# A change to a kernel

A Trainium2 kernel in raw Bass. Each change is traced through the code before it is run; then its result is given, and at the end why.

## The inputs

The reference program's inputs, by name, type and shape:

~~~text
x: float32 [16, 512, 512]
cond_2048: float32 [16, 1024]
mask_BxS_ik0: int32 [16, 512]
mask_BxSx1_fk1: float32 [16, 512, 1]
L0_cond_norm_scale: float32 [512]
L0_cond_norm_bias: float32 [512]
L0_cond_Wq: float32 [512, 512]
L0_cond_bq: float32 [512]
L0_cond_Wk: float32 [512, 512]
L0_cond_bk: float32 [512]
L0_cond_Wv: float32 [512, 512]
L0_cond_bv: float32 [512]
L0_cond_film_emb_W: float32 [1024, 1024]
L0_cond_film_emb_b: float32 [1024]
L0_cond_film_norm_scale: float32 [512]
L0_cond_film_norm_bias: float32 [512]
L0_cond_film_out_W: float32 [512, 512]
L0_cond_film_out_b: float32 [512]
L1_cond_ln_w: float32 [512]
L1_cond_ln_b: float32 [512]
L1_cond_Wq: float32 [512, 512]
L1_cond_bq: float32 [512]
L1_cond_Wk: float32 [512, 512]
L1_cond_bk: float32 [512]
L1_cond_Wv: float32 [512, 512]
L1_cond_bv: float32 [512]
L1_cond_W_emb: float32 [1024, 1024]
L1_cond_b_emb: float32 [1024]
L1_cond_ln2_w: float32 [512]
L1_cond_ln2_b: float32 [512]
L1_cond_W_out: float32 [512, 512]
L1_cond_b_out: float32 [512]
~~~

## The kernel

This version passes the check below. Parts that the changes do not touch are left out, as marked.

~~~python
from contextlib import ExitStack
import concourse.bass as bass
from concourse import mybir
F32, F16, BF16, I32 = mybir.dt.float32, mybir.dt.float16, mybir.dt.bfloat16, mybir.dt.int32
ALU = mybir.AluOpType
ACT = mybir.ActivationFunctionType
AX = mybir.AxisListType
P = 128
B, T, D, E = 16, 512, 512, 1024
NT, NC, NE = T // P, D // P, E // P
HEADS = (16, 8)
EPS = 1e-5
# ... lines 13 to 17 left out
HI, LO = 0, 1
# ... lines 19 to 21 left out
PROJ, TR, TAIL = 0, 3, 5
def build(nc, x, cond, mask0, mask1, w, vec, out):
    with ExitStack() as ctx:
        def sb(name, shape, dt):
            return ctx.enter_context(nc.sbuf_tensor(name, shape, dt))
        def sem(name):
            return ctx.enter_context(nc.semaphore(name))
# ... lines 29 to 35 stand in the diff
        Ks = sb("Ks", [P, 2, NT, D], F16)
        Vs = sb("Vs", [P, 2, NT, D], F16)
        qT = sb("qT", [P, 2, NC, T], F16)
        hT = sb("hT", [P, 2, NC, T], F16)
        af = sb("af", [P, D], F32)
        As = sb("As", [P, 2, D], F16)
# ... lines 42 to 48 stand in the diff
        ident = sb("ident", [P, P], F32)
        rows = sb("rows", [2 * NV, P], F32)
        cols = sb("cols", [P, 2 * NV], F32)
        embT = sb("embT", [P, NE, B], F32)
        tab = [sb(f"tab{L}", [P, B, 12], F32) for L in range(2)]
# ... lines 54 to 69 left out
        xbs = sb("xbs", [P, NT, 6], F32)
        xmv = sb("xmv", [P, NT, 2], F32)
        xvar = sb("xvar", [P, NT], F32)
        xr_std = sb("xr_std", [P, NT], F32)
# ... lines 74 to 77 left out
        ynb = sb("ynb", [P, NT], F32)
        mhalf = sb("mhalf", [P, NT], F32)
        ps = ctx.enter_context(nc.psum_tensor("ps", [P, 8, 512], F32))
        AM, AR, S, INV = 0, 6, 12, 18
        CK, CQ, CV, CO, EPSY = 24, 25, 26, 27, 28
        TMP = 30
        FILM, VAL = 4, 5
        def raw(m):
            return wsp[1][:, m].rearrange("p a k n -> p (a k n)").bitcast(F32).rearrange("p (k n) -> p k n", k=NC)
        stage = (xr[1][:, :, :], xin[1][:, :, :])
        def wraw(L, m):
            return raw(m) if L == 0 else stage[m % 2]
        def quarter(i):
            return stage[i % 2].rearrange("p t n -> p (t n)").rearrange("p (k n) -> p k n", k=NE)
# ... lines 92 to 98 stand in the diff
        dve_prep = sem("dve_prep")
        pe_xt, pe_k, pe_q, pe_v, pe_kt, pe_qt = (sem(f"pe_{n}") for n in ("xt", "k", "q", "v", "kt", "qt"))
        pe_at, pe_y, pe_yt, pe_o = (sem(f"pe_{n}") for n in ("at", "y", "yt", "o"))
        act_xhi, act_kf, act_ke, act_khi, act_qe, act_qhi, act_vhi = (sem(f"act_{n}") for n in ("xhi", "kf", "ke", "khi", "qe", "qhi", "vhi"))
        act_ahi, act_yh, act_th, act_hhi = (sem(f"act_{n}") for n in ("ahi", "yh", "th", "hhi"))
        dve_xst, dve_xag, dve_xvar, dve_xh, dve_xlo = (sem(f"dve_{n}") for n in ("xst", "xag", "xvar", "xh", "xlo"))
        dve_kmax, dve_ksum, dve_klo, dve_kb, dve_kb1 = (sem(f"dve_{n}") for n in ("kmax", "ksum", "klo", "kb", "kb1"))
# ... lines 106 to 114 stand in the diff
            return ap.rearrange("p (h e) -> p h e", h=HEADS[L])
        def per_head(ap, L):
            return ap[:, 0:HEADS[L]].rearrange("p (h e) -> p h e", e=1).to_broadcast((P, HEADS[L], D // HEADS[L]))
        x_rows = x.rearrange("b (t p) d -> b p t d", p=P)
        out_rows = out.rearrange("b (t p) d -> b p t d", p=P)
        def reused(u, n):
            return not (isinstance(u, int) and u < n)
        def count(eng, n):
            return n if isinstance(n, int) else eng.snap(eng.to_reg(n))
# ... lines 124 to 130 stand in the diff
                r = NV * L
                for name, n in (("g", 4), ("lnb", 4), ("fs", 4), ("fb", 4), ("bk", 4), ("be", 8)):
                    sp.dma_start(rows[r:r + n, :], vec[L][name].rearrange("(r p) -> r p", p=P)).then_inc(s_rows, 16)
                    r += n
            for m in range(4):
                sp.dma_start(raw(m), w[0][m].rearrange("(k p) n -> p k n", p=P)).then_inc(s_w0[m], 16)
                if m == 0:
                    sp.dma_start(vtmp[0:B, 0, :].bitcast(I32), mask0).then_inc(s_small, 16)
# ... lines 139 to 184 left out
            def store(b, u):
                for t in range(NT):
# ... lines 187 to 193 stand in the diff
                load_mask(2 * i + 2, 1, i, i + 2)
                store(i - 1, 2 * i)
# ... lines 196 to 203 stand in the diff
                return nc.gpsimd.tensor_tensor(o, a, b, op)
            pool.memset(ident[:, :], 0.0).then_inc(pool_const, 1)
# ... lines 206 to 226 left out
            def mask_add(u, L):
# ... lines 228 to 230 left out
                if L == 0:
                    pool.tensor_scalar(madd[:, :], madd[:, :].bitcast(I32), 1.0, MASKED, ALU.is_equal, ALU.mult).then_inc(pool_madd, 1)
                else:
                    pool.tensor_scalar(madd[:, :], madd[:, :], 1.0, 1.0e6, ALU.subtract, ALU.mult).then_inc(pool_madd, 1)
            def x_std(u):
                pool.wait_ge(dve_xvar, u + 1)
                tt(xr_std[:, :], xvar[:, :], mhalf[:, :], ALU.pow).then_inc(pool_xstd, 1)
# ... lines 238 to 244 stand in the diff
                u_is_0 = Bu is None
                v = u - 1
                def key_mask(c):
                    pool.wait_ge(act_kf, 4 * u + c + 1)
                    if c == 0:
                        pool.wait_ge(pool_madd, u + 1)
                    tt(kf[:, c, :], kf[:, c, :], madd[:, :], ALU.add).then_inc(pool_km, 1)
                def key_norm(c):
# ... lines 253 to 256 left out
                    pool.tensor_scalar(kf[:, c, :], kf[:, c, :], rk[:, c:c + 1], PS, ALU.mult, ALU.mult).then_inc(pool_kn, 1)
                def query_shift(t):
                    pool.wait_ge(dve_qmax, 4 * u + t + 1)
                    tt(heads(qf[:, t, :], A[0]), heads(qf[:, t, :], A[0]), per_head(nqmax[:, t], A[0]), ALU.add).then_inc(pool_qs, 1)
                def query_norm(t):
# ... lines 262 to 267 stand in the diff
                if A:
                    if u_is_0:
# ... lines 270 to 276 left out
                if Bu:
                    pool.wait_ge(dve_film, Bu[0] + 1)
                    if reused(u, 2):
                        pool.wait_ge(dve_z, 4 * v)
                    pool.tensor_copy(ghs[:, :], tab[Bu[0]][:, bass.ds(Bu[1], 1), 4:12].rearrange("p a c -> p (a c)")).then_inc(pool_gh, 1)
                if A:
                    if A[0] == 0:
                        pool.wait_ge(s_x, 16 * (A[1] + 1))
                    if reused(u, 2) and not late:
# ... lines 286 to 314 stand in the diff
                    query_norm(0)
                    query_shift(2)
# ... lines 317 to 337 stand in the diff
                step(2 * i, (1, i - 1), (0, i), (0, i + 1))
                step(2 * i + 1, (0, i + 1), (1, i - 1), (1, i))
            step(30, (1, 14), (0, 15), None)
            prepare(31, 1, 15)
            step(31, (1, 15), (1, 14), None)
            step(32, None, (1, 15), None)
        @block.scalar
        def _(act):
            def split_weights(L, ms):
                for m in ms:
# ... lines 348 to 351 left out
                    for k in range(NC):
                        last = nc.scalar.activation(wsp[L][:, m, HI, k, :], wraw(L, m)[:, k, :], ACT.Copy, scale=gs[:, m, k:k + 1])
                    last.then_inc(act_whi, 1)
            def prepare(u):
                for j in range(NC):
                    act.wait_ge(pe_xt, 4 * u + j + 1)
                    if j == 0 and reused(u, 1):
                        act.wait_ge(pe_v, 4 * u)
                    nc.scalar.activation(xT[:, HI, j, :], ps[:, TR + j % 2, :], ACT.Copy).then_inc(act_xhi, 1)
            def step(u, A, Bu, N, between=None):
                v = u - 1
                def keys(c):
# ... lines 364 to 370 left out
                    bias = kbias if A[0] == 0 else bkp[:, 1]
                    nc.scalar.activation(kf[:, c, :], ps[:, PROJ + c % 3, :], ACT.Identity, bias=bias[:, c:c + 1],
                                         scale=c1(A[0], CK)).then_inc(act_kf, 1)
                def key_exp(c):
                    act.wait_ge(dve_kmax, 4 * u + c + 1)
                    nc.scalar.activation(kf[:, c, :], kf[:, c, :], ACT.Exp, bias=nkmax[:, c:c + 1],
# ... lines 377 to 385 stand in the diff
                    nc.scalar.activation(qf[:, t, :], qf[:, t, :], ACT.Exp).then_inc(act_qe, 1)
                def tanh(c):
# ... lines 388 to 408 stand in the diff
                    if c == 0 and Bu:
                        act.wait_ge(pe_y, 4 * u)
                    nc.scalar.activation(qT[:, HI, c, :], ps[:, TR + c % 2, :], ACT.Copy, scale=PS).then_inc(act_qhi, 1)
                if A:
                    keys(0)
                if Bu:
                    act.wait_ge(dve_af, v + 1)
                    if reused(u, 2):
# ... lines 417 to 475 stand in the diff
                step(2 * i, (1, i - 1), (0, i), (0, i + 1))
                step(2 * i + 1, (0, i + 1), (1, i - 1), (1, i))
            step(30, (1, 14), (0, 15), None)
            prepare(31)
            step(31, (1, 15), (1, 14), None)
            step(32, None, (1, 15), None)
        @block.vector
        def _(dve):
            ts, stt, tt = nc.vector.tensor_scalar, nc.vector.scalar_tensor_tensor, nc.vector.tensor_tensor
            steps = [0]
            def link(ins):
                steps[0] += 1
                ins.then_inc(dve_pro, 1)
                dve.wait_ge(dve_pro, steps[0])
# ... lines 490 to 540 left out
            def film(L):
# ... lines 542 to 556 left out
                gain, shift = tab[L][:, :, 4:8], tab[L][:, :, 8:12]
                link(stt(a, gain, -1.0, gain, ALU.mult, ALU.max))
                link(stt(b, shift, -1.0, shift, ALU.mult, ALU.max))
                link(ts(film_t[:, 1, :, :], film_t[:, 1, :, :], 2.0, None, ALU.mult))
                link(stt(film_t[:, 0, :, :], film_t[:, 0, :, :], 2.0 * ROOT, film_t[:, 1, :, :], ALU.mult, ALU.add))
# ... lines 562 to 587 stand in the diff
            def all_masked(u, b):
                dve.wait_ge(pool_madd, u + 1)
                nc.vector.reduce_max(nan0[:, 0:1], madd[:, :], AX.X).then_inc(dve_kb1, 1)
                dve.wait_ge(dve_kb1, 2 * b + 1)
                ts(nan0[:, 1:2], nan0[:, 0:1], 10.0, 0.0, ALU.mult, ALU.mult).then_inc(dve_kb1, 1)
                dve.wait_ge(dve_kb1, 2 * b + 2)
# ... lines 594 to 601 stand in the diff
                    nc.vector.bn_stats(ybs[:, t, :], ps[:, TAIL + (1 + t) % 3, :]).then_inc(dve_yst, 1)
                    n = count(dve, 4 * v + t + 1)
                    dve.wait_ge(s_rows, 16 * 12)
                    dve.wait_ge(dve_yst, n)
                    nc.vector.bn_aggr(ymv[:, t, :], ybs[:, t, :]).then_inc(dve_yag, 1)
                    dve.wait_ge(dve_yag, 4 * v + t + 1)
                    ts(yvar[:, t:t + 1], ymv[:, t, 1:2], c1(Bu[0], EPSY), None, ALU.add).then_inc(dve_yvar, 1)
                def y_shift(t):
                    dve.wait_ge(pool_ystd, 4 * v + t + 1)
                    stt(ynb[:, t:t + 1], ymv[:, t, 0:1], -1.0, yr_std[:, t:t + 1], ALU.mult, ALU.mult).then_inc(dve_ynb, 1)
                def query(t):
                    dve.wait_ge(pe_q, 4 * u + t + 1)
                    if t == 0 and Bu:
                        dve.wait_ge(pe_qt, 4 * u)
                    stt(qf[:, t, :], ps[:, PROJ + (4 + t) % 3, :], c1(A[0], CQ), bc[A[0]][:, 0, :], ALU.mult, ALU.add).then_inc(dve_q, 1)
                    dve.wait_ge(dve_q, 4 * u + t + 1)
                    nc.vector.reduce_max(nqmax[:, t, 0:HEADS[A[0]]], heads(qf[:, t, :], A[0]), AX.X, negate=True).then_inc(dve_qmax, 1)
                def query_sum(t):
                    dve.wait_ge(act_qe, 4 * u + t + 1)
                    h = HEADS[A[0]]
                    nc.vector.reduce_sum(qsum[:, t, 0:h], heads(qf[:, t, :], A[0]), AX.X).then_inc(dve_qs, 1)
                    dve.wait_ge(dve_qs, 4 * u + t + 1)
                    nc.vector.reciprocal(rq[:, t, 0:h], qsum[:, t, 0:h]).then_inc(dve_rq, 1)
                def film_in(c):
                    dve.wait_ge(pe_yt, 4 * v + c + 1)
# ... lines 627 to 640 stand in the diff
                        dve.wait_ge(dve_vlo, 4 * u + t - 1)
                    stt(vtmp[:, t % 2, :], ps[:, PROJ + (8 + t) % 3, :], c1(A[0], CV), bc[A[0]][:, 1, :], ALU.mult, ALU.add).then_inc(dve_v, 1)
                def v_lo(t):
                    dve.wait_ge(act_vhi, 4 * u + t + 1)
                    stt(Vs[:, LO, t, :], vtmp[:, t % 2, :], vms[:, t:t + 1], Vs[:, HI, t, :], ALU.mult, ALU.subtract).then_inc(dve_vlo, 1)
                def k_lo(t):
                    dve.wait_ge(act_khi, 4 * u + t + 1)
                    stt(Ks[:, LO, t, :], ps[:, TR + t % 2, :], 1.0, Ks[:, HI, t, :], ALU.mult, ALU.subtract).then_inc(dve_klo, 1)
                def q_lo(c):
                    dve.wait_ge(act_qhi, 4 * u + c + 1)
                    stt(qT[:, LO, c, :], ps[:, TR + c % 2, :], PS, qT[:, HI, c, :], ALU.mult, ALU.subtract).then_inc(dve_qlo, 1)
                def output(t):
                    dve.wait_ge(pe_o, 4 * v + t + 1)
                    L, b = Bu
                    if t == 0:
# ... lines 656 to 762 stand in the diff
                    x_lo(u, j)
            dve.wait_ge(s_small, 48)
            link(ts(vtmp[0:B, 0, :], vtmp[0:B, 0, :].bitcast(I32), 1.0, -1.0, ALU.is_equal, ALU.mult))
            zc, tc = z[0:B, :, :].rearrange("p a n -> p (a n)"), th[0:B, :, :].rearrange("p a n -> p (a n)")
# ... lines 767 to 777 left out
            def norm_vectors(L):
# ... lines 779 to 782 left out
                nc.vector.tensor_copy(c1(L, TMP + 4), gabs[:, 0:1]).then_inc(dve_bias, 1)
# ... lines 784 to 786 left out
                film(1)
            norm_vectors(0)
# ... lines 789 to 797 stand in the diff
                step(2 * i, (1, i - 1), (0, i), (0, i + 1))
                step(2 * i + 1, (0, i + 1), (1, i - 1), (1, i))
            step(30, (1, 14), (0, 15), None)
            prepare(31, 1, 15)
            step(31, (1, 15), (1, 14), None)
            step(32, None, (1, 15), None)
        @block.tensor
# ... lines 805 to 812 stand in the diff
                if j == 0:
                    pe.wait_ge(dve_xh, 4 * u + 4)
# ... lines 815 to 823 stand in the diff
                    if L == 0:
                        pe.wait_ge(s_w0[m], 16)
# ... lines 826 to 828 left out
                    W = wraw(L, m)
                    if m == WK:
                        for c in range(NC):
                            for k in range(NC):
                                last = mm(ps[:, TAIL, c:c + 1], W[:, k, P * c:P * c + P], af[:, P * k:P * k + 1],
                                          start=(k == 0), stop=(k == NC - 1))
                    else:
                        for k in range(NC):
                            last = mm(ps[:, TAIL + m, :], af[:, P * k:P * k + P], W[:, k, :], start=(k == 0), stop=(k == NC - 1))
# ... lines 838 to 848 left out
            def step(u, A, Bu, N, between=None):
# ... lines 850 to 857 left out
                def keys(c):
# ... lines 859 to 866 left out
                    W = wsp[A[0]][:, WK]
                    product(PROJ + c % 3, lambda a, k: W[:, a, k, P * c:P * c + P], lambda b, k: xT[:, b, k, :]).then_inc(pe_k, 1)
                def queries(t):
                    if t < 3:
                        pe.wait_ge(act_kf, 4 * u + t + 2)
                    else:
                        pe.wait_ge(dve_q, 4 * u + 1)
                    if t == 0:
                        pe.wait_ge(dve_wlo, 4 * A[0] + 2)
                    W = wsp[A[0]][:, WQ]
                    product(PROJ + (4 + t) % 3, lambda a, k: xT[:, a, k, P * t:P * t + P], lambda b, k: W[:, b, k, :]).then_inc(pe_q, 1)
                def values(t):
                    if t < 3:
                        pe.wait_ge(dve_q, 4 * u + t + 2)
                    else:
                        pe.wait_ge(dve_v, 4 * u + 1)
                    if t == 0:
                        pe.wait_ge(dve_wlo, 4 * A[0] + 3)
                    W = wsp[A[0]][:, WV]
                    product(PROJ + (8 + t) % 3, lambda a, k: xT[:, a, k, P * t:P * t + P], lambda b, k: W[:, b, k, :]).then_inc(pe_v, 1)
                def attention():
# ... lines 888 to 892 left out
                    for c in range(NC):
                        n = 0
                        for a, b in PRODUCTS:
                            for t in range(NT):
                                last = mm(ps[:, TAIL, P * c:P * c + P], st[:, a, t, P * c:P * c + P], mv[:, b, t, P * c:P * c + P],
# ... lines 898 to 900 left out
                def ys(t):
# ... lines 902 to 909 left out
                    for c in range(NC):
                        for n, (a, b) in enumerate(PRODUCTS):
                            last = mm(ps[:, TAIL + (1 + t) % 3, P * c:P * c + P], qT[:, a, c, P * t:P * t + P], As[:, b, P * c:P * c + P],
                                      start=(n == 0), stop=(n == 2))
                    last.then_inc(pe_y, 1)
                def y_transpose(c):
# ... lines 916 to 926 stand in the diff
                        pe.wait_ge(pool_kn, 4 * u + 4)
                    if t >= 2:
                        pe.wait_ge(dve_klo, 4 * u + t - 1)
                    elif Bu:
                        pe.wait_ge(dve_z, 4 * v + 3 + t)
                    for c in range(NC):
                        last = nc.tensor.transpose(ps[:, TR + t % 2, P * c:P * c + P], kf[:, c, P * t:P * t + P], ident[:, :])
                    last.then_inc(pe_kt, 1)
                def q_transpose(c):
                    if c == 0:
# ... lines 937 to 944 stand in the diff
                        last = nc.tensor.transpose(ps[:, TR + c % 2, P * t:P * t + P], qf[:, t, P * c:P * c + P], ident[:, :])
# ... lines 946 to 952 stand in the diff
                    else:
                        pe.wait_ge(dve_o, 4 * v + 1)
                    W = wsp[Bu[0]][:, WO]
                    product(TAIL + (5 + t) % 3, lambda a, k: hT[:, a, k, P * t:P * t + P], lambda b, k: W[:, b, k, :]).then_inc(pe_o, 1)
# ... lines 957 to 972 left out
                if A:
                    queries(0)
                if Bu:
                    ys(3)
# ... lines 977 to 1011 stand in the diff
            pe.wait_ge(dve_pro, 4)
            for k in range(NE):
                nc.tensor.transpose(ps[:, TR + 1, B * k:B * k + B], z[0:B, k // 4, P * (k % 4):P * (k % 4) + P], ident[0:B, 0:B])
            for L in range(2):
                for t in range(NT):
                    c = (NE + NT * L + t) * B
                    last = nc.tensor.transpose(ps[:, TR + 1, c:c + B], vtmp[0:B, L, P * t:P * t + P], ident[0:B, 0:B])
            last.then_inc(pe_pro, 1)
# ... lines 1020 to 1027 stand in the diff
                bias(1)
                film(1)
                pe.wait_ge(dve_film, 2)
            step(1, (0, 1), (0, 0), None, between=second_layer)
# ... lines 1032 to 1065 left out
~~~

## The check

Each version is built for the chip and then run in the instruction-level simulator with its race detector on. The run must end, and the outputs must be finite and agree with the reference within bounds. A version can fail by a data race, a semaphore race, a deadlock, NaN or inf, wrong values, a read of memory that it has not written, or a refusal by the build. The simulator fills memory that was never written with NaN and refuses most reads of bytes that still belong to an earlier tile.

## Change 1, to the kernel above

~~~diff
--- before.py
+++ after.py
@@ -29,7 +29,8 @@
         wsp = [sb(f"wsp{L}", [P, 4, 2, NC, D], F16) for L in range(2)]
         xin = [sb(f"xin{L}", [P, NT, D], F32) for L in range(2)]
         xr = [sb(f"xr{L}", [P, NT, D], F32) for L in range(2)]
-        nrm = sb("nrm", [P, NT, D], F32)
+        xh = sb("xh", [P, NT, D], F32)
+        yh = sb("yh", [P, NT, D], F32)
         xT = sb("xT", [P, 2, NC, T], F16)
         kf = sb("kf", [P, NC, T], F32)
         qf = sb("qf", [P, NT, D], F32)
@@ -42,7 +43,6 @@
         vtmp = sb("vtmp", [P, 2, D], F32)
         z = sb("z", [P, 2, T], F32)
         th = sb("th", [P, 2, T], F32)
-        ost = sb("ost", [P, 2, D], F32)
         madd = sb("madd", [P, T], F32)
         bc = [sb(f"bc{L}", [P, 3, D], F32) for L in range(2)]
         diag = [sb(f"diag{L}", [P, D], BF16) for L in range(2)]
@@ -92,7 +92,7 @@
         s_x, s_rows, s_bc, s_small, s_mask, s_zero = sem("s_x"), sem("s_rows"), sem("s_bc"), sem("s_small"), sem("s_mask"), sem("s_zero")
         s_w0 = [sem(f"s_w0_{m}") for m in range(4)]
         s_stage = [sem("s_stageA"), sem("s_stageB")]
-        s_store = [sem("s_store0"), sem("s_store1")]
+        s_store = [sem(f"s_store{t}") for t in range(NT)]
         pool_const, dve_pro, act_pro, pool_pro, pe_pro = sem("pool_const"), sem("dve_pro"), sem("act_pro"), sem("pool_pro"), sem("pe_pro")
         pe_bias, pe_film, act_whi, dve_wlo, dve_film = sem("pe_bias"), sem("pe_film"), sem("act_whi"), sem("dve_wlo"), sem("dve_film")
         dve_am, pool_am, dve_scale, dve_bias = sem("dve_am"), sem("pool_am"), sem("dve_scale"), sem("dve_bias")
@@ -106,9 +106,9 @@
         dve_q, dve_qmax, dve_qs, dve_rq, dve_qlo = (sem(f"dve_{n}") for n in ("q", "qmax", "qs", "rq", "qlo"))
         dve_v, dve_vlo, dve_af, dve_alo = (sem(f"dve_{n}") for n in ("v", "vlo", "af", "alo"))
         dve_yst, dve_yag, dve_yvar, dve_ynb = (sem(f"dve_{n}") for n in ("yst", "yag", "yvar", "ynb"))
-        dve_z, dve_h, dve_hlo, dve_o = (sem(f"dve_{n}") for n in ("z", "h", "hlo", "o"))
-        pool_vm, pool_gh, pool_km, pool_kn, pool_qs, pool_qn, pool_xr, pool_xstd, pool_ystd, pool_madd = (
-            sem(f"pool_{n}") for n in ("vm", "gh", "km", "kn", "qs", "qn", "xr", "xstd", "ystd", "madd"))
+        dve_z, dve_h, dve_o = (sem(f"dve_{n}") for n in ("z", "h", "o"))
+        pool_vm, pool_gh, pool_km, pool_kn, pool_qs, pool_qn, pool_xr, pool_xstd, pool_ystd, pool_madd, pool_hlo = (
+            sem(f"pool_{n}") for n in ("vm", "gh", "km", "kn", "qs", "qn", "xr", "xstd", "ystd", "madd", "hlo"))
         def c1(L, j):
             return sc[L][:, j:j + 1]
         def heads(ap, L):
@@ -124,7 +124,7 @@
         block = ctx.enter_context(nc.Block())
         @block.sync
         def _(sp):
-            for t in range(2):
+            for t in range(NT):
                 sp.sem_inc(s_store[t], 16)
             sp.dma_start(xin[0][:, :, :], x_rows[0]).then_inc(s_x, 16)
             for L in range(2):
@@ -187,7 +187,7 @@
                     n = count(sp, 4 * u + t + 1)
                     sp.wait_ge(s_rows, 16 * 12)
                     sp.wait_ge(dve_o, n)
-                    sp.dma_start(out_rows[b][:, t, :], ost[:, t % 2, :]).then_inc(s_store[t % 2], 16)
+                    sp.dma_start(out_rows[b][:, t, :], xr[1][:, t, :]).then_inc(s_store[t], 16)
             with sp.Fori(1, B - 1) as i:
                 load_x(i + 1, 2 * i - 1)
                 load_mask(2 * i + 1, 0, i + 1, i + 1)
@@ -196,8 +196,8 @@
             load_mask(31, 1, 15, 16)
             store(14, 30)
             store(15, 31)
-            for t in range(2):
-                sp.wait_ge(s_store[t], 16 * (2 * B + 1))
+            for t in range(NT):
+                sp.wait_ge(s_store[t], 16 * (B + 1))
         @block.gpsimd
         def _(pool):
             def tt(o, a, b, op):
@@ -238,7 +238,9 @@
             def prepare(u, L, b):
                 x_std(u)
                 mask_add(u, L)
-            def residual(u, L, t):
+            def residual(u, L, b, t):
+                if L == 1:
+                    pool.wait_ge(s_store[t], 16 * (b + 1))
                 tt(xr[L][:, t, :], xin[L][:, t, :], bc[L][:, 2, :], ALU.add).then_inc(pool_xr, 1)
             def step(u, A, Bu, N, between=None):
                 late = Bu is not None and A is not None and A[0] == Bu[0]
@@ -262,6 +264,9 @@
                     pool.wait_ge(dve_rq, 4 * u + t + 1)
                     pool.wait_ge(act_qe, 4 * u + t + 1)
                     tt(heads(qf[:, t, :], A[0]), heads(qf[:, t, :], A[0]), per_head(rq[:, t], A[0]), ALU.mult).then_inc(pool_qn, 1)
+                def h_lo(c):
+                    pool.wait_ge(act_hhi, 4 * v + c + 1)
+                    tt(hT[:, LO, c, :], z[:, c % 2, :], hT[:, HI, c, :], ALU.subtract).then_inc(pool_hlo, 1)
                 def y_std(t):
                     pool.wait_ge(dve_yvar, 4 * v + t + 1)
                     tt(yr_std[:, t:t + 1], yvar[:, t:t + 1], mhalf[:, 0:1], ALU.pow).then_inc(pool_ystd, 1)
@@ -286,29 +291,31 @@
                         pool.wait_ge(dve_o, 4 * v)
                     key_mask(0)
                     if not late:
-                        residual(u, A[0], 0)
-                        residual(u, A[0], 1)
+                        residual(u, *A, 0)
+                        residual(u, *A, 1)
                     key_mask(1)
                 if Bu:
                     y_std(0)
                 if A:
                     if not late:
-                        residual(u, A[0], 2)
+                        residual(u, *A, 2)
                     key_mask(2)
                 if Bu:
                     y_std(1)
                 if A:
+                    if N:
+                        x_std(u + 1)
+                    key_mask(3)
+                if Bu:
+                    y_std(2)
+                if A:
                     if not late:
-                        residual(u, A[0], 3)
-                    key_mask(3)
-                if Bu:
-                    y_std(2)
-                if A:
+                        residual(u, *A, 3)
+                if Bu:
+                    y_std(3)
+                if A:
+                    query_shift(0)
                     key_norm(0)
-                if Bu:
-                    y_std(3)
-                if A:
-                    query_shift(0)
                     key_norm(1)
                     query_shift(1)
                     key_norm(2)
@@ -317,21 +324,29 @@
                     key_norm(3)
                     query_norm(1)
                     query_shift(3)
+                if Bu:
+                    h_lo(0)
+                    h_lo(1)
+                if A:
                     query_norm(2)
                     query_norm(3)
+                if Bu:
+                    h_lo(2)
+                    h_lo(3)
+                if A:
                     if N:
                         mask_add(u + 1, N[0])
-                        x_std(u + 1)
                     if between:
                         between()
                     if late:
                         pool.wait_ge(dve_o, 4 * u)
                         for t in range(NT):
-                            residual(u, A[0], t)
+                            residual(u, *A, t)
             prepare(0, 0, 0)
             bounds(0, (0, 1, 2))
-            step(0, (0, 0), None, (0, 1))
+            step(0, (0, 0), None, None)
             bounds(0, (3, 4))
+            prepare(1, 0, 1)
             step(1, (0, 1), (0, 0), None, between=lambda: bounds(1, (0, 1, 2, 3, 4)))
             prepare(2, 1, 0)
             with pool.Fori(1, B - 1) as i:
@@ -377,9 +392,9 @@
                                          accum_out=ksum[:, c:c + 1]).then_inc(act_ke, 1)
                 def y_norm(t):
                     act.wait_ge(dve_ynb, 4 * v + t + 1)
-                    if t == 0:
-                        act.wait_ge(pe_xt, 4 * v + 4 + (4 if A else 0))
-                    nc.scalar.activation(nrm[:, t, :], ps[:, TAIL + (1 + t) % 3, :], ACT.Identity, bias=ynb[:, t:t + 1],
+                    if t == 0 and reused(u, 2):
+                        act.wait_ge(pe_yt, 4 * v)
+                    nc.scalar.activation(yh[:, t, :], ps[:, TAIL + (1 + t) % 3, :], ACT.Identity, bias=ynb[:, t:t + 1],
                                          scale=yr_std[:, t:t + 1]).then_inc(act_yh, 1)
                 def query_exp(t):
                     act.wait_ge(pool_qs, 4 * u + t + 1)
@@ -388,21 +403,21 @@
                     act.wait_ge(dve_z, 4 * v + c + 1)
                     if c >= 2 or reused(u, 2):
                         act.wait_ge(dve_h, 4 * v + c - 1)
-                    nc.scalar.activation(th[:, c % 2, :], z[:, c % 2, :], ACT.Tanh).then_inc(act_th, 1)
+                    nc.scalar.activation(th[:, c % 2, :], z[:, c % 2, :], ACT.Tanh, scale=c1(Bu[0], INV + FILM)).then_inc(act_th, 1)
                 def h_hi(c):
                     act.wait_ge(dve_h, 4 * v + c + 1)
                     if c == 0 and reused(u, 2):
                         act.wait_ge(pe_o, 4 * v)
-                    nc.scalar.activation(hT[:, HI, c, :], z[:, c % 2, :], ACT.Copy, scale=c1(Bu[0], S + FILM)).then_inc(act_hhi, 1)
+                    nc.scalar.activation(hT[:, HI, c, :], z[:, c % 2, :], ACT.Copy).then_inc(act_hhi, 1)
                 def k_hi(t):
                     act.wait_ge(pe_kt, 4 * u + t + 1)
-                    if t == 0 and Bu:
-                        act.wait_ge(pe_at, u)
                     nc.scalar.activation(Ks[:, HI, t, :], ps[:, TR + t % 2, :], ACT.Copy).then_inc(act_khi, 1)
                 def v_hi(t):
                     act.wait_ge(dve_v, 4 * u + t + 1)
                     if t == 0:
                         act.wait_ge(pool_vm, u + 1)
+                        if Bu:
+                            act.wait_ge(pe_at, u)
                     nc.scalar.activation(Vs[:, HI, t, :], vtmp[:, t % 2, :], ACT.Copy, scale=vms[:, t:t + 1]).then_inc(act_vhi, 1)
                 def q_hi(c):
                     act.wait_ge(pe_qt, 4 * u + c + 1)
@@ -417,59 +432,65 @@
                         act.wait_ge(pe_y, 4 * v)
                     nc.scalar.activation(As[:, HI, :], af[:, :], ACT.Copy).then_inc(act_ahi, 1)
                 if A:
+                    key_exp(0)
                     keys(1)
-                    key_exp(0)
+                    key_exp(1)
                     keys(2)
-                    key_exp(1)
                 if Bu:
                     y_norm(0)
                 if A:
+                    key_exp(2)
                     keys(3)
-                    key_exp(2)
                 if Bu:
                     y_norm(1)
+                    y_norm(2)
                 if A:
                     key_exp(3)
-                if Bu:
-                    y_norm(2)
-                if A:
                     query_exp(0)
                 if Bu:
                     y_norm(3)
                 if A:
                     query_exp(1)
+                    query_exp(2)
                 if Bu:
                     tanh(0)
                     tanh(1)
+                if A:
+                    query_exp(3)
+                if Bu:
                     h_hi(0)
-                if A:
-                    query_exp(2)
-                if Bu:
+                    h_hi(1)
                     tanh(2)
-                    h_hi(1)
-                if A:
-                    query_exp(3)
-                if Bu:
                     tanh(3)
+                if A:
+                    v_hi(0)
+                if Bu:
                     h_hi(2)
                     h_hi(3)
                 if A:
-                    for t in range(NT):
-                        k_hi(t)
-                        v_hi(t)
+                    k_hi(0)
+                    k_hi(1)
+                    v_hi(1)
+                    k_hi(2)
+                    k_hi(3)
+                    v_hi(2)
+                    q_hi(0)
+                    q_hi(1)
+                    v_hi(3)
                     if between:
                         between()
+                    q_hi(2)
+                    q_hi(3)
                     if N:
                         prepare(u + 1)
-                    for c in range(NC):
-                        q_hi(c)
             act.wait_ge(dve_pro, 2)
             nc.scalar.activation(th[0:B, :, :].rearrange("p a n -> p (a n)"), z[0:B, :, :].rearrange("p a n -> p (a n)"),
                                  ACT.Tanh).then_inc(act_pro, 1)
             prepare(0)
             split_weights(0, (WK, WQ, WV))
-            step(0, (0, 0), None, (0, 1))
+            step(0, (0, 0), None, None)
             split_weights(0, (WO,))
+            prepare(1)
             step(1, (0, 1), (0, 0), None, between=lambda: split_weights(1, (WK, WQ, WV, WO)))
             prepare(2)
             with act.Fori(1, B - 1) as i:
@@ -562,26 +583,24 @@
                 nc.vector.reduce_max(c1(L, AM + FILM), film_t[:, 0, :, :].rearrange("p c b -> p (c b)"), AX.X).then_inc(dve_am, 1)
                 dve.wait_ge(pool_am, 5 * L + 5)
                 power(L, c1(L, AR + FILM), FILM)
+                link(ts(tab[L][:, :, 4:12], tab[L][:, :, 4:12], c1(L, S + FILM), None, ALU.mult))
                 tt(c1(L, CO), c1(L, INV + WO), c1(L, INV + FILM), ALU.mult).then_inc(dve_film, 1)
                 dve.wait_ge(dve_film, L + 1)
-            def x_stats(u, L, b):
-                if L == 0:
+            def x_stats(u, L, b, t):
+                if L == 0 and t == 0:
                     dve.wait_ge(s_x, 16 * (b + 1))
+                nc.vector.bn_stats(xbs[:, t, :], xin[L][:, t, :]).then_inc(dve_xst, 1)
+            def x_mean(u):
                 for t in range(NT):
-                    nc.vector.bn_stats(xbs[:, t, :], xin[L][:, t, :]).then_inc(dve_xst, 1)
-                for t in range(NT):
-                    n = count(dve, 4 * u + t + 1)
-                    dve.wait_ge(s_rows, 16 * 12)
-                    dve.wait_ge(dve_xst, n)
                     nc.vector.bn_aggr(xmv[:, t, :], xbs[:, t, :]).then_inc(dve_xag, 1)
                 dve.wait_ge(dve_xag, 4 * u + 4)
                 ts(xvar[:, :], xmv[:, :, 1], EPS, XS ** -2, ALU.add, ALU.mult).then_inc(dve_xvar, 1)
             def x_norm(u, L, t):
                 if t == 0:
                     dve.wait_ge(pool_xstd, u + 1)
-                    if reused(u, 2):
-                        dve.wait_ge(pe_yt, 4 * u - 4)
-                ts(nrm[:, t, :], xin[L][:, t, :], xmv[:, t, 0:1], xr_std[:, t:t + 1], ALU.subtract, ALU.mult).then_inc(dve_xh, 1)
+                    if reused(u, 1):
+                        dve.wait_ge(pe_xt, 4 * u)
+                ts(xh[:, t, :], xin[L][:, t, :], xmv[:, t, 0:1], xr_std[:, t:t + 1], ALU.subtract, ALU.mult).then_inc(dve_xh, 1)
             def x_lo(u, j):
                 dve.wait_ge(act_xhi, 4 * u + j + 1)
                 stt(xT[:, LO, j, :], ps[:, TR + j % 2, :], 1.0, xT[:, HI, j, :], ALU.mult, ALU.subtract).then_inc(dve_xlo, 1)
@@ -594,8 +613,10 @@
                 ts(kbias[:, :], bkp[:, 0, :], nan0[:, 1:2], None, ALU.add).then_inc(dve_kb, 1)
             def step(u, A, Bu, N, between=None):
                 v = u - 1
-                def key_max(c):
+                def key_max(c, stats=False):
                     dve.wait_ge(pool_km, 4 * u + c + 1)
+                    if stats:
+                        dve.wait_ge(dve_xst, 4 * u + 8)
                     nc.vector.reduce_max(nkmax[:, c:c + 1], kf[:, c, :], AX.X, negate=True).then_inc(dve_kmax, 1)
                 def y_stats(t):
                     dve.wait_ge(pe_y, 4 * v + t + 1)
@@ -627,14 +648,11 @@
                     if c == 0:
                         dve.wait_ge(pool_gh, v + 1)
                     if c >= 2 or reused(u, 2):
-                        dve.wait_ge(dve_hlo, 4 * v + c - 1)
+                        dve.wait_ge(pool_hlo, 4 * v + c - 1)
                     ts(z[:, c % 2, :], ps[:, TR + c % 2, :], ghs[:, c:c + 1], ghs[:, 4 + c:5 + c], ALU.mult, ALU.add).then_inc(dve_z, 1)
                 def silu(c):
                     dve.wait_ge(act_th, 4 * v + c + 1)
                     stt(z[:, c % 2, :], th[:, c % 2, :], 1.0, z[:, c % 2, :], ALU.add, ALU.mult).then_inc(dve_h, 1)
-                def h_lo(c):
-                    dve.wait_ge(act_hhi, 4 * v + c + 1)
-                    stt(hT[:, LO, c, :], z[:, c % 2, :], c1(Bu[0], S + FILM), hT[:, HI, c, :], ALU.mult, ALU.subtract).then_inc(dve_hlo, 1)
                 def value(t):
                     dve.wait_ge(pe_v, 4 * u + t + 1)
                     if t >= 2 or Bu:
@@ -656,107 +674,123 @@
                         dve.wait_ge(pool_xr, 4 * u + 4 if L == 0 and A and A[0] == 1 else 4 * v + 4)
                         if L == 0 and isinstance(u, int) and u == 1:
                             dve.wait_ge(pe_film, 8)
-                    if L == 0:
-                        dst = xin[1][:, t, :]
-                    else:
-                        dve.wait_ge(s_store[t % 2], 16 * (2 * b + t // 2 + 1))
-                        dst = ost[:, t % 2, :]
-                    stt(dst, ps[:, TAIL + (5 + t) % 3, :], c1(L, CO), xr[L][:, t, :], ALU.mult, ALU.add).then_inc(dve_o, 1)
+                    dst = xin[1] if L == 0 else xr[1]
+                    stt(dst[:, t, :], ps[:, TAIL + (5 + t) % 3, :], c1(L, CO), xr[L][:, t, :], ALU.mult, ALU.add).then_inc(dve_o, 1)
+                if A:
+                    key_max(0)
                 if Bu:
                     dve.wait_ge(pe_at, v + 1)
                     if reused(u, 2):
                         dve.wait_ge(dve_alo, v)
                     stt(af[:, :], ps[:, TAIL, :], 1.0 / PS, diag[Bu[0]][:, :], ALU.mult, ALU.mult).then_inc(dve_af, 1)
-                if A:
-                    key_max(0)
-                if Bu:
                     dve.wait_ge(act_ahi, v + 1)
                     tt(As[:, LO, :], af[:, :], As[:, HI, :], ALU.subtract).then_inc(dve_alo, 1)
-                if A:
+                if N:
+                    x_stats(u + 1, *N, 0)
+                if Bu:
+                    y_stats(0)
+                if A:
+                    if N:
+                        x_stats(u + 1, *N, 1)
                     key_max(1)
                 if Bu:
-                    y_stats(0)
-                if A:
-                    key_max(2)
-                if Bu:
                     y_shift(0)
+                if N:
+                    x_stats(u + 1, *N, 2)
+                    x_stats(u + 1, *N, 3)
+                if Bu:
                     y_stats(1)
                 if A:
-                    key_max(3)
+                    key_max(2, stats=bool(N))
+                if N:
+                    x_mean(u + 1)
                 if Bu:
                     y_shift(1)
                     y_stats(2)
                 if A:
+                    key_max(3)
+                if Bu:
+                    y_shift(2)
+                if N:
+                    x_norm(u + 1, N[0], 0)
+                    x_norm(u + 1, N[0], 1)
+                if A:
                     query(0)
                 if Bu:
-                    y_shift(2)
                     y_stats(3)
                 if A:
                     dve.wait_ge(act_ke, 4 * u + 4)
                     nc.vector.reciprocal(rk[:, :], ksum[:, :]).then_inc(dve_ksum, 1)
+                if N:
+                    x_norm(u + 1, N[0], 2)
                 if Bu:
                     y_shift(3)
+                if N:
+                    x_norm(u + 1, N[0], 3)
                 if A:
                     query(1)
                     query_sum(0)
-                if Bu:
-                    film_in(0)
-                if A:
                     query(2)
                     query_sum(1)
-                if Bu:
+                    query(3)
+                if Bu:
+                    film_in(0)
                     film_in(1)
+                if A:
+                    query_sum(2)
+                if Bu:
                     silu(0)
-                if A:
-                    query(3)
-                if Bu:
                     silu(1)
-                    h_lo(0)
+                if A:
+                    query_sum(3)
+                    value(0)
+                if Bu:
                     film_in(2)
-                if A:
-                    query_sum(2)
-                if Bu:
-                    h_lo(1)
                     film_in(3)
+                if A:
+                    v_lo(0)
+                if Bu:
                     silu(2)
-                if A:
-                    query_sum(3)
-                if Bu:
-                    h_lo(2)
                     silu(3)
-                    h_lo(3)
-                if A:
+                if A:
+                    value(1)
                     k_lo(0)
-                    value(0)
-                    v_lo(0)
                     k_lo(1)
-                    if N:
-                        x_stats(u + 1, *N)
-                    value(1)
                     v_lo(1)
+                    value(2)
                     k_lo(2)
-                    value(2)
-                    if N:
-                        for t in range(NT):
-                            x_norm(u + 1, N[0], t)
+                    k_lo(3)
                     v_lo(2)
-                    k_lo(3)
                     value(3)
-                    if N and N[0] == 0:
-                        all_masked(u + 1, N[1])
+                    q_lo(0)
+                    q_lo(1)
                     v_lo(3)
                 if between:
                     between()
+                if Bu:
+                    output(0)
+                if A:
+                    q_lo(2)
+                    q_lo(3)
+                if Bu:
+                    output(1)
+                if N:
+                    x_lo(u + 1, 0)
+                    x_lo(u + 1, 1)
+                if Bu:
+                    output(2)
+                if N:
+                    if N[0] == 0:
+                        all_masked(u + 1, N[1])
+                    x_lo(u + 1, 2)
+                    x_lo(u + 1, 3)
+                if Bu:
+                    output(3)
+            def prepare(u, L, b):
                 for t in range(NT):
-                    if Bu:
-                        output(t)
-                    if A and N:
-                        x_lo(u + 1, t)
-                if A:
-                    for c in range(NC):
-                        q_lo(c)
-            def prepare(u, L, b):
-                x_stats(u, L, b)
+                    x_stats(u, L, b, t)
+                dve.wait_ge(dve_xst, 4 * u + 4)
+                x_mean(u)
                 for t in range(NT):
                     x_norm(u, L, t)
                 for j in range(NC):
@@ -789,9 +823,11 @@
             prepare(0, 0, 0)
             split_weights(0, (WK, WQ, WV))
             all_masked(0, 0)
-            step(0, (0, 0), None, (0, 1))
+            step(0, (0, 0), None, None)
             split_weights(0, (WO,))
             film(0)
+            prepare(1, 0, 1)
+            all_masked(1, 1)
             step(1, (0, 1), (0, 0), None, between=second_layer)
             prepare(2, 1, 0)
             with dve.Fori(1, B - 1) as i:
@@ -805,8 +841,6 @@
         def _(pe):
             mm = nc.tensor.matmul
             def prepare(u):
-                if u:
-                    pe.wait_ge(dve_qlo, 4 * u)
                 for j in range(NC):
                     x_transpose(u, j)
             def x_transpose(u, j):
@@ -815,9 +849,9 @@
                 if j >= 2:
                     pe.wait_ge(dve_xlo, 4 * u + j - 1)
                 elif reused(u, 1):
-                    pe.wait_ge(dve_klo, 4 * u - 1 + j)
+                    pe.wait_ge(dve_qlo, 4 * u - 1 + j)
                 for t in range(NT):
-                    last = nc.tensor.transpose(ps[:, TR + j % 2, P * t:P * t + P], nrm[:, t, P * j:P * j + P], ident[:, :])
+                    last = nc.tensor.transpose(ps[:, TR + j % 2, P * t:P * t + P], xh[:, t, P * j:P * j + P], ident[:, :])
                 last.then_inc(pe_xt, 1)
             def bias(L):
                 for m in (WK, WQ, WV):
@@ -916,11 +950,12 @@
                     if c == 0:
                         pe.wait_ge(act_yh, 4 * v + 4)
                     if c < 2:
-                        pe.wait_ge(dve_qlo, 4 * v + 3 + c)
+                        if not A:
+                            pe.wait_ge(dve_qlo, 4 * v + 3 + c)
                     else:
                         pe.wait_ge(dve_z, 4 * v + c - 1)
                     for t in range(NT):
-                        last = nc.tensor.transpose(ps[:, TR + c % 2, P * t:P * t + P], nrm[:, t, P * c:P * c + P], ident[:, :])
+                        last = nc.tensor.transpose(ps[:, TR + c % 2, P * t:P * t + P], yh[:, t, P * c:P * c + P], ident[:, :])
                     last.then_inc(pe_yt, 1)
                 def k_transpose(t):
                     if t == 0:
@@ -937,8 +972,6 @@
                         pe.wait_ge(pool_qn, 4 * u + 4)
                     if c >= 2:
                         pe.wait_ge(dve_qlo, 4 * u + c - 1)
-                    elif N:
-                        pe.wait_ge(dve_xlo, 4 * u + 7 + c)
                     else:
                         pe.wait_ge(dve_klo, 4 * u + 3 + c)
                     for t in range(NT):
@@ -946,7 +979,7 @@
                     last.then_inc(pe_qt, 1)
                 def output(t):
                     if t == 0:
-                        pe.wait_ge(dve_hlo, 4 * v + 4)
+                        pe.wait_ge(pool_hlo, 4 * v + 4)
                         pe.wait_ge(dve_wlo, 4 * Bu[0] + 4)
                     if t < 3:
                         pe.wait_ge(act_yh, 4 * v + t + 2)
@@ -977,35 +1010,44 @@
                 if A:
                     queries(1)
                     queries(2)
+                    queries(3)
                 if Bu:
                     y_transpose(0)
                     y_transpose(1)
                 if A:
-                    queries(3)
+                    values(0)
                 if Bu:
                     y_transpose(2)
-                if A:
-                    values(0)
-                if Bu:
                     y_transpose(3)
                 if A:
+                    values(1)
                     k_transpose(0)
-                    values(1)
                     k_transpose(1)
+                    values(2)
                     k_transpose(2)
-                    values(2)
                     k_transpose(3)
                     values(3)
+                    q_transpose(0)
+                    q_transpose(1)
                 if between:
                     between()
-                for t in range(NT):
-                    if Bu:
-                        output(t)
-                    if A and N:
-                        x_transpose(u + 1, t)
-                if A:
-                    for c in range(NC):
-                        q_transpose(c)
+                if Bu:
+                    output(0)
+                if A:
+                    q_transpose(2)
+                    q_transpose(3)
+                if Bu:
+                    output(1)
+                if N:
+                    x_transpose(u + 1, 0)
+                    x_transpose(u + 1, 1)
+                if Bu:
+                    output(2)
+                if N:
+                    x_transpose(u + 1, 2)
+                    x_transpose(u + 1, 3)
+                if Bu:
+                    output(3)
             pe.wait_ge(pool_const, 5)
             pe.wait_ge(s_rows, 16 * 12)
             nc.tensor.transpose(ps[:, TR, 0:2 * NV], rows[:, :], ident[0:2 * NV, 0:2 * NV]).then_inc(pe_pro, 1)
@@ -1020,8 +1062,9 @@
             pe.wait_ge(dve_pro, 8)
             prepare(0)
             bias(0)
-            step(0, (0, 0), None, (0, 1))
+            step(0, (0, 0), None, None)
             film(0)
+            prepare(1)
             pe.wait_ge(dve_film, 1)
             def second_layer():
                 pe.wait_ge(act_yh, 4)
~~~

### Trace

1. Hunks in order.
 - Buffers: `nrm` splits into `xh` and `yh` (8 KiB each per partition), and `ost` (4 KiB) goes.
 - Semaphores: `s_store` grows to 4, and `dve_hlo` becomes `pool_hlo`.
 - Sync: stores read `xr[1][:, t, :]`; the end count is 16*(B+1).
 - Pool: `residual` gets a store wait, `h_lo` arrives, `x_std(u + 1)` moves before `key_mask(3)`, and `prepare(1, 0, 1)` is added.
 - Scalar: `y_norm` writes `yh`, `tanh` gets a scale, `h_hi` loses one, the `pe_at` wait moves to `v_hi(0)`, and the step is reordered.
 - Vector: `tab` is prescaled, `x_stats` is split per t, `x_mean` is new, `output` writes in place into `xr[1]`, and the step is reordered so that `output(3)` comes last.
 - Tensor: `y_transpose` and `q_transpose` waits are cut, `x_transpose` waits on `dve_qlo`, and the step is reordered.

2. Space. The listed tensors before the change: 64 KiB wsp, 32 xin and xr, 8 nrm, 8 xT, 16 kf and qf, 16 Ks and Vs, 16 qT and hT, 4 af and As, 16 vtmp/z/th/ost, 2 madd, 12 bc, 2 diag, about 3 for ident, rows, embT and tab. That is about 199 KiB, and the net change is +4. The left-out declarations prevent an exact total; about 203 KiB plus small columns stays under the 208 usable.

3. Does the in-place store lose data? `residual` for (1, b) waits `s_store[t]` >= 16*(b+1). For b=0 the initial `sem_inc` of 16 meets it. For b=1, 32 needs the store of batch 0, which is the last reader of those bytes. For b=15, 256 needs stores 0 to 14. The tail wait 16*17 is the initial increment plus 16 stores. Each t has its own semaphore, so no other DMA can fill the count. Closed.

4. FiLM numbers. `tab[L][:, :, 4:12]` is multiplied by S, so z is S times its former value. `tanh` scales by INV, `silu` gives (tanh+1)*z still carrying S, and `h_hi` and `h_lo` no longer multiply. `CO` keeps INV of FILM. The new `link` waits before `dve_film`. On Pool, `h_lo` reads `z` and `hT`, both SBUF, legal for that engine. `film_in(2)` waits `pool_hlo` 4v+1, so `z` slot 0 is free. Closed.

5. Removed waits. `v_hi(0)` now holds `pe_at` u and precedes every `k_hi` on the Scalar queue, so Ks is covered too. `y_transpose` with A has no TR wait for c<2; the previous users of TR are `x_transpose(u, 2)` and `(u, 3)`, read by `x_lo`. The projections read `xT[:, LO]`, so a wait on `dve_xlo` belongs in `keys`; those lines are left out. For `xh`, `x_norm` waits `pe_xt` 4u, after all transposes of step u. For `yh`, `pe_yt` 4v covers the previous step.

6. Deadlock question. Pool `x_std(u + 1)` waits `dve_xvar`, from `x_mean` after `key_max(2)`, whose `key_mask(2)` precedes `x_std` on Pool. `key_mask(3)` follows, feeding `key_max(3)`, then `key_exp(3)`. `y_norm(2)` on Scalar needs `y_shift(2)`, after `key_max(3)`, needing `y_std(2)`, after `key_mask(3)`. `query_exp(0)` needs `query_shift(0)`, after `y_std(3)`, after `y_stats(3)`, after `query(0)`, which waits only on PE. No cycle appears.

7. Who orders the layer-1 input between its writer and its reader, both on Vector? `output(t)` with L=0 writes `xin[1][:, t, :]`; `x_stats` with L=1 reads it. Its only wait is `if L == 0 and t == 0: dve.wait_ge(s_x, ...)`, so for L=1 there is none of its own. In the loop, take i=1, step 3 (u=3, v=2). DVE starts with `key_max(0)`, waiting `pool_km` 13. Pool issued `pool.wait_ge(dve_o, 4 * v)` = 8 before `key_mask(0)`. Step 2 brings `dve_o` to 4*1+4 = 8, so all four writes are complete. Then `x_stats(4, 1, 1, 0)` is safe. Closed inside the loop by `key_max(0)` coming first.

8. The same question outside the loop: `step(1, (0, 1), (0, 0), None, ...)` followed by `prepare(2, 1, 0)`. With N None the Vector tail of step 1 is `output(0)`, `q_lo(2)`, `q_lo(3)`, `output(1)`, `output(2)`, `output(3)`. Then `prepare` runs `x_stats(2, 1, 0, t)` for t=0..3 at once. Its first wait, `dve_xst` >= 12, comes after the reads.
 - `output(0)`: PE `output(3)` waits `dve_o` 4v+1 = 1, and DVE `output(3)` waits `pe_o` 4. Slice 0 is ordered.
 - `output(1)`, `(2)`, `(3)`: the remaining waits on Vector are `pe_o` 3 and 4. PE waits for `dve_o` only up to 1. Pool, being `late`, waits `dve_o` 4 before its residuals, but nothing on Vector waits for those before `x_stats`.
 So slices 1, 2 and 3 of `xin[1]` are written and then read with no semaphore between.

9. Did the earlier version have an edge there? Its tail was all outputs, then `q_lo(0)` to `q_lo(3)`. `q_transpose(3)` waited `dve_qlo` 4u+2, that is `q_lo(1)`, issued after `output(3)` on the strict-FIFO Vector queue. `act_qhi` 4u+4 followed it, and `q_lo(3)` waited on that. Vector thus had evidence that the outputs had finished before `x_stats`. Moving the `q_lo` calls ahead of outputs 1 to 3 removed that path.

10. Does queue order suffice instead? The Trainium skill's Vector page says the drain does not make a same-engine read after write safe and that the compiler wants a semaphore. It also measured that one intervening op removes the stale read, so silicon may be fine here. The detector judges ordering, and this kernel waits on itself for far more distant pairs: `dve.wait_ge(dve_alo, v)` before rewriting `af` a whole step later, and `dve_xst` in `key_max(2, stats=True)`.

11. The end repeats it: `step(30, (1, 14), (0, 15), None)` then `prepare(31, 1, 15)` has the same tail, with slices 1 to 3 of `xin[1]` unordered. The other new prologue, `prepare(1, 0, 1)`, reads `xin[0]` loaded by DMA under `s_x` 32, so it is sound.

12. Weighing: space, in-place stores, FiLM scaling and issue order all hold on the printed lines. The one unclosed access is `xin[1][:, 1:4]` written by `output` and read by `x_stats` in `prepare(2, 1, 0)`, present on every schedule. The forecast is a data race reported there; the doubt left is whether the detector accepts same-queue order at a distance of a few instructions.

Verdict before the run: it fails with a data race (chance of passing: 27 in 100).

### Result

The version failed with a data race.

~~~text
RaceCondition: Single-core race (core 0)
READ(xin1) without proper synchronization with prior op WRITE(xin1) which is DVE instruction #346, but this READ is only synchronized with DVE instructions through #343.
Prior Instruction I-2147 : DVE TensorScalarPtr wait:S[pe_o]>=2 out=[dt.float32@xin1_set+512:[[2048, 128], [1, 512]]] in=[dt.float32@ps_set+2560:[[4096, 128], [1, 512]], dt.float32@sc0_set+27:[[40, 128], [1, 1]], dt.float32@xr0_set+512:[[2048, 128], [1, 512]]] op0=AluOpType.mult reverse0=False op1=AluOpType.add reverse1=False apply_transpose=False is_tensor_scalar_addr=False is_scalar_tensor_tensor=True is_tensor_tensor_scan=False negate_second_output=False  update:S[dve_o]++1
Current Instruction I-2153 : DVE BNStats out=[dt.float32@xbs_set+6:[[24, 128], [1, 6]]] in=[dt.float32@xin1_set+512:[[2048, 128], [1, 512]]]  update:S[dve_xst]++1
~~~

## Trying a fix

Step 8 found this fault: the READ at `xin1_set+512` is `x_stats(2, 1, 0, 1)`, the prior WRITE, #346, is `output(1)`, and #343 is `output(0)`. Before its reads, `prepare` must wait for `dve_o`; this also mends `prepare(31, 1, 15)`, named in step 11.

~~~diff
--- before.py
+++ after.py
@@ -788,4 +788,6 @@
                     output(3)
             def prepare(u, L, b):
+                if L == 1:
+                    dve.wait_ge(dve_o, 4 * u - 4)
                 for t in range(NT):
                     x_stats(u, L, b, t)
~~~

The wait asks for `dve_o` 4 before `prepare(2, 1, 0)` and 120 before `prepare(31, 1, 15)`. Those are the counts after the four outputs of steps 1 and 30, so every slice is complete and no later event is needed; a deadlock is ruled out. Layer 0 is untouched and no space is added. The loop already has its order through `pool_km`. The doubt left is a second fault, in left-out lines or the cut bank waits, which the first report hid. Chance of passing: 84 in 100.

The patched version passed the check.

The run confirms that the added `dve_o` wait removes the reported race and that no second fault was hidden behind it for the check; the patched version was not run on a chip. The patch cures the fault for the check with a true ordering edge and keeps the reorder. No run tested the 120 at the second call alone.

## Why change 1 failed

The deciding rule, from the message, is that an earlier place on the same queue is not synchronization between a Vector instruction that writes bytes and a later Vector instruction that reads them. Before the change, the chain `dve_qlo` 4u+2, `pe_qt`, `act_qhi` 4u+4 proved all outputs complete. The Trainium skill's Vector page measured that one intervening op removes such a stale read. Three ops lie between each write and its read here.

On a chip. Only the checker objects to this; by the code and the pages no harm to the result on a chip follows (not run).

The trace in hindsight. Step 8 decided it, with step 9 naming the lost protection; the message shows one of the slices forecast.

Step 6 is false in saying that `query(0)` "waits only on PE": it also has `dve.wait_ge(dve_q, 4 * u + t + 1)` on its own increment, which closes no cycle. Step 5 is off by one on `xh`: `pe_xt` 4u in `x_norm(u, L, t)` covers the transposes up to `x_transpose(u - 1, 3)`, the last reader of the old `xh`, so the conclusion stands. Step 12 is false in calling the read in `prepare(2, 1, 0)` the one unclosed access: the read in `prepare(31, 1, 15)`, found in step 11, is unordered in the same way.

Step 2's total and step 5's `keys` wait rested on left-out lines. The result settles step 10's doubt: for these Vector instructions the detector rejects order that comes only from the queue, even with three instructions between. The patched version's pass supports the space and deadlock findings within the check. The second site in step 11, `prepare(31, 1, 15)`, is not in the message, which reports one pair only; the patched version guards it too.

To carry over. When a reorder moves the waits that proved an engine's final writes complete ahead of those writes, check each later read of those bytes on that engine, prologue and epilogue calls included, for a wait that covers those writes.
